# Layer 1 moved to split f32r weights streamed through the parameter rings, with a new step schedule and a new split of work between engines

A Trainium2 kernel in raw Bass, reviewed for correctness before it was run.

## The reference

~~~python
import numpy as np
import jax
import jax.numpy as jnp
def _softmax(x, axis=-1):
    return jax.nn.softmax(x, axis=axis)
def _gelu(x):
    return jax.nn.gelu(x, approximate=True)
def _silu(x):
    return jax.nn.silu(x)
def _sigmoid(x):
    return jax.nn.sigmoid(x)
def _layernorm(x, axis=-1, eps=1e-05):
    m = jnp.mean(x, axis=axis, keepdims=True)
    v = jnp.var(x, axis=axis, keepdims=True)
    return (x - m) / jnp.sqrt(v + eps)
def _scatter_add(tgt, idx, src, axis=0):
    return tgt.at[idx].add(src)
def _segment_sum(src, seg, n):
    return jax.ops.segment_sum(src, seg, n)
kernel_name = 'mk_dlrm_tower_d1_rec_r8_cdc325'
def setup_inputs(seed: int=0):
    np.random.seed(seed)
    _w = jnp.asarray
    def _rec_inputs():
        import jax
        import jax.numpy as jnp
        _tk = jax.random.key(seed)
        dense_ctx = jax.random.normal(jax.random.fold_in(_tk, 190), (512, 16), jnp.float32)
        ids = jnp.stack([jax.random.randint(jax.random.fold_in(_tk, 200 + f), (512,), 0, v, jnp.int32) for f, v in enumerate([1000, 125000, 1250, 1250, 1250, 125000, 1000, 125000, 1000, 12500, 12500, 1250, 1000, 1250, 1250, 1250, 12500, 12500, 1250, 1250, 1000, 12500, 1250, 1000, 1250, 1250, 1000, 1000, 1000, 1250, 1250, 12500, 1000, 12500, 1000, 1250, 1250, 1250, 1000, 1250])], axis=1)
        tbl_0 = 0.05 * jax.random.normal(jax.random.fold_in(_tk, 500 + 0), (1000, 64), jnp.float32)
        tbl_1 = 0.05 * jax.random.normal(jax.random.fold_in(_tk, 500 + 1), (125000, 64), jnp.float32)
        tbl_2 = 0.05 * jax.random.normal(jax.random.fold_in(_tk, 500 + 2), (1250, 64), jnp.float32)
        tbl_3 = 0.05 * jax.random.normal(jax.random.fold_in(_tk, 500 + 3), (1250, 64), jnp.float32)
        tbl_4 = 0.05 * jax.random.normal(jax.random.fold_in(_tk, 500 + 4), (1250, 64), jnp.float32)
        tbl_5 = 0.05 * jax.random.normal(jax.random.fold_in(_tk, 500 + 5), (125000, 64), jnp.float32)
        tbl_6 = 0.05 * jax.random.normal(jax.random.fold_in(_tk, 500 + 6), (1000, 64), jnp.float32)
        tbl_7 = 0.05 * jax.random.normal(jax.random.fold_in(_tk, 500 + 7), (125000, 64), jnp.float32)
        tbl_8 = 0.05 * jax.random.normal(jax.random.fold_in(_tk, 500 + 8), (1000, 64), jnp.float32)
        tbl_9 = 0.05 * jax.random.normal(jax.random.fold_in(_tk, 500 + 9), (12500, 64), jnp.float32)
        tbl_10 = 0.05 * jax.random.normal(jax.random.fold_in(_tk, 500 + 10), (12500, 64), jnp.float32)
        tbl_11 = 0.05 * jax.random.normal(jax.random.fold_in(_tk, 500 + 11), (1250, 64), jnp.float32)
        tbl_12 = 0.05 * jax.random.normal(jax.random.fold_in(_tk, 500 + 12), (1000, 64), jnp.float32)
        tbl_13 = 0.05 * jax.random.normal(jax.random.fold_in(_tk, 500 + 13), (1250, 64), jnp.float32)
        tbl_14 = 0.05 * jax.random.normal(jax.random.fold_in(_tk, 500 + 14), (1250, 64), jnp.float32)
        tbl_15 = 0.05 * jax.random.normal(jax.random.fold_in(_tk, 500 + 15), (1250, 64), jnp.float32)
        tbl_16 = 0.05 * jax.random.normal(jax.random.fold_in(_tk, 500 + 16), (12500, 64), jnp.float32)
        tbl_17 = 0.05 * jax.random.normal(jax.random.fold_in(_tk, 500 + 17), (12500, 64), jnp.float32)
        tbl_18 = 0.05 * jax.random.normal(jax.random.fold_in(_tk, 500 + 18), (1250, 64), jnp.float32)
        tbl_19 = 0.05 * jax.random.normal(jax.random.fold_in(_tk, 500 + 19), (1250, 64), jnp.float32)
        tbl_20 = 0.05 * jax.random.normal(jax.random.fold_in(_tk, 500 + 20), (1000, 64), jnp.float32)
        tbl_21 = 0.05 * jax.random.normal(jax.random.fold_in(_tk, 500 + 21), (12500, 64), jnp.float32)
        tbl_22 = 0.05 * jax.random.normal(jax.random.fold_in(_tk, 500 + 22), (1250, 64), jnp.float32)
        tbl_23 = 0.05 * jax.random.normal(jax.random.fold_in(_tk, 500 + 23), (1000, 64), jnp.float32)
        tbl_24 = 0.05 * jax.random.normal(jax.random.fold_in(_tk, 500 + 24), (1250, 64), jnp.float32)
        tbl_25 = 0.05 * jax.random.normal(jax.random.fold_in(_tk, 500 + 25), (1250, 64), jnp.float32)
        tbl_26 = 0.05 * jax.random.normal(jax.random.fold_in(_tk, 500 + 26), (1000, 64), jnp.float32)
        tbl_27 = 0.05 * jax.random.normal(jax.random.fold_in(_tk, 500 + 27), (1000, 64), jnp.float32)
        tbl_28 = 0.05 * jax.random.normal(jax.random.fold_in(_tk, 500 + 28), (1000, 64), jnp.float32)
        tbl_29 = 0.05 * jax.random.normal(jax.random.fold_in(_tk, 500 + 29), (1250, 64), jnp.float32)
        tbl_30 = 0.05 * jax.random.normal(jax.random.fold_in(_tk, 500 + 30), (1250, 64), jnp.float32)
        tbl_31 = 0.05 * jax.random.normal(jax.random.fold_in(_tk, 500 + 31), (12500, 64), jnp.float32)
        tbl_32 = 0.05 * jax.random.normal(jax.random.fold_in(_tk, 500 + 32), (1000, 64), jnp.float32)
        tbl_33 = 0.05 * jax.random.normal(jax.random.fold_in(_tk, 500 + 33), (12500, 64), jnp.float32)
        tbl_34 = 0.05 * jax.random.normal(jax.random.fold_in(_tk, 500 + 34), (1000, 64), jnp.float32)
        tbl_35 = 0.05 * jax.random.normal(jax.random.fold_in(_tk, 500 + 35), (1250, 64), jnp.float32)
        tbl_36 = 0.05 * jax.random.normal(jax.random.fold_in(_tk, 500 + 36), (1250, 64), jnp.float32)
        tbl_37 = 0.05 * jax.random.normal(jax.random.fold_in(_tk, 500 + 37), (1250, 64), jnp.float32)
        tbl_38 = 0.05 * jax.random.normal(jax.random.fold_in(_tk, 500 + 38), (1000, 64), jnp.float32)
        tbl_39 = 0.05 * jax.random.normal(jax.random.fold_in(_tk, 500 + 39), (1250, 64), jnp.float32)
        _rk = jax.random.fold_in(_tk, 7)
        W_top1 = 0.0354441 * jax.random.normal(jax.random.fold_in(_tk, 801), (796, 512), jnp.float32)
        W_top2 = 0.0441942 * jax.random.normal(jax.random.fold_in(_tk, 802), (512, 256), jnp.float32)
        W_top3 = 0.0625 * jax.random.normal(jax.random.fold_in(_tk, 803), (256, 1), jnp.float32)
        b_top1 = jnp.zeros((512,), jnp.float32)
        b_top2 = jnp.zeros((256,), jnp.float32)
        return (dense_ctx, ids, tbl_0, tbl_1, tbl_2, tbl_3, tbl_4, tbl_5, tbl_6, tbl_7, tbl_8, tbl_9, tbl_10, tbl_11, tbl_12, tbl_13, tbl_14, tbl_15, tbl_16, tbl_17, tbl_18, tbl_19, tbl_20, tbl_21, tbl_22, tbl_23, tbl_24, tbl_25, tbl_26, tbl_27, tbl_28, tbl_29, tbl_30, tbl_31, tbl_32, tbl_33, tbl_34, tbl_35, tbl_36, tbl_37, tbl_38, tbl_39, W_top1, b_top1, W_top2, b_top2, W_top3)
    dense_ctx, ids, tbl_0, tbl_1, tbl_2, tbl_3, tbl_4, tbl_5, tbl_6, tbl_7, tbl_8, tbl_9, tbl_10, tbl_11, tbl_12, tbl_13, tbl_14, tbl_15, tbl_16, tbl_17, tbl_18, tbl_19, tbl_20, tbl_21, tbl_22, tbl_23, tbl_24, tbl_25, tbl_26, tbl_27, tbl_28, tbl_29, tbl_30, tbl_31, tbl_32, tbl_33, tbl_34, tbl_35, tbl_36, tbl_37, tbl_38, tbl_39, W_top1, b_top1, W_top2, b_top2, W_top3 = _rec_inputs()
    def _L0_rec_setup():
        import jax, jax.numpy as jnp
        import numpy as np
        B, N, E = (1024, 40, 64)
        P = N * (N - 1) // 2
        def _pair_indices(n):
            row, col = ([], [])
            for i in range(n - 1):
                for j in range(i + 1, n):
                    row.append(i)
                    col.append(j)
            return (np.asarray(row), np.asarray(col))
        key = jax.random.key(seed)
        k1, k2 = jax.random.split(key)
        inputs = jax.random.normal(k1, (B, N, E), dtype=jnp.float32)
        std = float(np.sqrt(2.0 / (E + E)))
        param = jax.random.normal(k2, (E, P, E), dtype=jnp.float32) * std
        return {'inputs': inputs, 'param': param}
    _L0_rec_all = _L0_rec_setup()
    _L0_rec_in = {k: v for k, v in _L0_rec_all.items() if k in ('param',)}
    del _L0_rec_all
    return {'dense_ctx': dense_ctx, 'ids': ids, 'tbl_0': tbl_0, 'tbl_1': tbl_1, 'tbl_2': tbl_2, 'tbl_3': tbl_3, 'tbl_4': tbl_4, 'tbl_5': tbl_5, 'tbl_6': tbl_6, 'tbl_7': tbl_7, 'tbl_8': tbl_8, 'tbl_9': tbl_9, 'tbl_10': tbl_10, 'tbl_11': tbl_11, 'tbl_12': tbl_12, 'tbl_13': tbl_13, 'tbl_14': tbl_14, 'tbl_15': tbl_15, 'tbl_16': tbl_16, 'tbl_17': tbl_17, 'tbl_18': tbl_18, 'tbl_19': tbl_19, 'tbl_20': tbl_20, 'tbl_21': tbl_21, 'tbl_22': tbl_22, 'tbl_23': tbl_23, 'tbl_24': tbl_24, 'tbl_25': tbl_25, 'tbl_26': tbl_26, 'tbl_27': tbl_27, 'tbl_28': tbl_28, 'tbl_29': tbl_29, 'tbl_30': tbl_30, 'tbl_31': tbl_31, 'tbl_32': tbl_32, 'tbl_33': tbl_33, 'tbl_34': tbl_34, 'tbl_35': tbl_35, 'tbl_36': tbl_36, 'tbl_37': tbl_37, 'tbl_38': tbl_38, 'tbl_39': tbl_39, 'W_top1': W_top1, 'b_top1': b_top1, 'W_top2': W_top2, 'b_top2': b_top2, 'W_top3': W_top3, 'L0_rec_param': _L0_rec_in['param']}
def reference(dense_ctx, ids, tbl_0, tbl_1, tbl_2, tbl_3, tbl_4, tbl_5, tbl_6, tbl_7, tbl_8, tbl_9, tbl_10, tbl_11, tbl_12, tbl_13, tbl_14, tbl_15, tbl_16, tbl_17, tbl_18, tbl_19, tbl_20, tbl_21, tbl_22, tbl_23, tbl_24, tbl_25, tbl_26, tbl_27, tbl_28, tbl_29, tbl_30, tbl_31, tbl_32, tbl_33, tbl_34, tbl_35, tbl_36, tbl_37, tbl_38, tbl_39, W_top1, b_top1, W_top2, b_top2, W_top3, L0_rec_param):
    import jax
    import jax.numpy as jnp
    def _L0_rec_ref(inputs, param):
        import jax, jax.numpy as jnp
        import numpy as np
        B, N, E = (1024, 40, 64)
        P = N * (N - 1) // 2
        def _pair_indices(n):
            row, col = ([], [])
            for i in range(n - 1):
                for j in range(i + 1, n):
                    row.append(i)
                    col.append(j)
            return (np.asarray(row), np.asarray(col))
        n = inputs.shape[1]
        rowidx, colidx = _pair_indices(n)
        p = inputs[:, rowidx]
        q = inputs[:, colidx]
        out = jnp.einsum('bie,fie,bif->bi', p, param, q)
        return out[:, None, :]
    e = jnp.stack([tbl_0[ids[:, 0]], tbl_1[ids[:, 1]], tbl_2[ids[:, 2]], tbl_3[ids[:, 3]], tbl_4[ids[:, 4]], tbl_5[ids[:, 5]], tbl_6[ids[:, 6]], tbl_7[ids[:, 7]], tbl_8[ids[:, 8]], tbl_9[ids[:, 9]], tbl_10[ids[:, 10]], tbl_11[ids[:, 11]], tbl_12[ids[:, 12]], tbl_13[ids[:, 13]], tbl_14[ids[:, 14]], tbl_15[ids[:, 15]], tbl_16[ids[:, 16]], tbl_17[ids[:, 17]], tbl_18[ids[:, 18]], tbl_19[ids[:, 19]], tbl_20[ids[:, 20]], tbl_21[ids[:, 21]], tbl_22[ids[:, 22]], tbl_23[ids[:, 23]], tbl_24[ids[:, 24]], tbl_25[ids[:, 25]], tbl_26[ids[:, 26]], tbl_27[ids[:, 27]], tbl_28[ids[:, 28]], tbl_29[ids[:, 29]], tbl_30[ids[:, 30]], tbl_31[ids[:, 31]], tbl_32[ids[:, 32]], tbl_33[ids[:, 33]], tbl_34[ids[:, 34]], tbl_35[ids[:, 35]], tbl_36[ids[:, 36]], tbl_37[ids[:, 37]], tbl_38[ids[:, 38]], tbl_39[ids[:, 39]]], axis=1)
    z = _L0_rec_ref(e, L0_rec_param)
    z = z.reshape(z.shape[0], -1)
    h = jnp.concatenate([z, dense_ctx], axis=1)
    h = jnp.maximum(h @ W_top1 + b_top1, 0.0)
    h = jnp.maximum(h @ W_top2 + b_top2, 0.0)
    y = h @ W_top3
    return y
_drawn_inputs = setup_inputs
def setup_inputs(seed=0):
    import zlib
    import numpy as np
    out = dict(_drawn_inputs(seed))
    spreads = {'b_top1': (0.0, 0.1), 'b_top2': (0.0, 0.1)}
    factors = {}
    for name, (base, spread) in spreads.items():
        noise = np.random.default_rng([zlib.crc32(name.encode()), seed]).standard_normal(out[name].shape)
        drawn = base * np.exp(spread * noise) if base else spread * noise
        out[name] = jnp.asarray(drawn.astype(out[name].dtype))
    for name, factor in factors.items():
        out[name] = (out[name] * factor).astype(out[name].dtype)
    return out
~~~

## The kernel before

This version passed the check below.

~~~python
import numpy as np
import concourse.bass as bass
from concourse import mybir
BATCH, FIELDS, EMB, DENSE = 512, 40, 64, 16
H1, H2 = 512, 256
P = 128
BT = BATCH // P
PAIRS = FIELDS * (FIELDS - 1) // 2
TILES = []
for _k in range(1, FIELDS):
    _ms = list(range((_k + 1) // 2))
    TILES += [(_k, m) for m in (_ms if _k % 2 else _ms[::-1])]
NT = len(TILES)
FIRST_TILE = {k: min(t for t, x in enumerate(TILES) if x[0] == k) for k in range(1, FIELDS)}
LAST_TILE = {k: max(t for t, x in enumerate(TILES) if x[0] == k) for k in range(1, FIELDS)}
SLOTS = NT // 2
QUADS = NT // 4
CHUNK = 16
CHUNKS = NT // CHUNK
ZT = 64
ZB = -(-NT // ZT)
Z_WINDOWS = ZT // 4
DENSE_ROW = 2 * ((NT % ZT) // 4)
def pair_index(i, j):
    return i * (2 * FIELDS - i - 1) // 2 + j - i - 1
def z_row(t, half):
    return P * (t // ZT) + 32 * (t % 4) + 2 * ((t % ZT) // 4) + half
def place_in_slot(t):
    a, b = TILES[t - t % 2][1], TILES[t - t % 2 + 1][1]
    return t % 2 if a <= b else 1 - t % 2
RAW_RING, LO_RING, STACK_RING = 3, 2, 5
G_RING, K_RING, U_RING, PROD_RING = 6, 3, 3, 4
AHEAD = 3
LO_ON_VECTOR = 3
def schedule():
    steps = [("T", 0), ("T", 1)]
    transposed = 2
    for s in range(SLOTS):
        t = 2 * s
        while transposed < FIELDS:
            k = transposed
            lead = 2 if k < 13 else 6
            if t + 1 >= FIRST_TILE[k] - lead and t >= FIRST_TILE[max(k - 1, 1)] - 1 or t + 1 >= FIRST_TILE[k]:
                steps.append(("T", k))
                transposed += 1
            else:
                break
        steps.append(("M", s))
        if s % 2 and s >= 3:
            steps.append(("S", s // 2 - 1))
    return steps
def pool_order():
    order, c = [], LO_ON_VECTOR
    for k in range(FIELDS):
        order.append(("gather", k))
        while c < CHUNKS and k >= TILES[CHUNK * (c - 2)][0] + 2:
            order.append(("lo", c))
            c += 1
    return order + [("lo", x) for x in range(c, CHUNKS)]
def build(nc, tables, ids, param, ident, sel, dense_sel, dense, w1, b1, w2, b2, w3, out):
    f32, f32r, i32 = mybir.dt.float32, mybir.dt.float32r, mybir.dt.int32
    ALU = mybir.AluOpType
    ACT = mybir.ActivationFunctionType
    STEPS = schedule()
    from contextlib import ExitStack
    ctx = ExitStack()
    with ctx:
        def sb(name, shape, dt=f32):
            return ctx.enter_context(nc.sbuf_tensor(name, shape, dt))
        def sem(name):
            return ctx.enter_context(nc.semaphore(name))
        ids_sb = sb("ids_sb", [P, BT, FIELDS], i32)
        ident_sb = sb("ident_sb", [P, P])
        sel_sb = sb("sel_sb", [P, 62])
        dsel_sb = sb("dsel_sb", [DENSE, 32])
        dense_sb = sb("dense_sb", [DENSE, BATCH])
        gathered = sb("gathered", [P, G_RING, BT, EMB])
        twice = sb("twice", [P, 2, BT, 2, EMB])
        e_pairs = sb("e_pairs", [P, FIELDS // 2, BATCH])
        e_hi = sb("e_hi", [P, K_RING, BATCH], f32r)
        e_lo = sb("e_lo", [P, K_RING, BATCH], f32r)
        raw = sb("raw", [P, RAW_RING, CHUNK // 2 * P])
        hi = sb("hi", [P, RAW_RING, CHUNK // 2 * P], f32r)
        lo = sb("lo", [P, LO_RING, CHUNK // 2 * P], f32r)
        stack = sb("stack", [P, STACK_RING, 2, CHUNK // 2 * P], f32r)
        prod = sb("prod", [P, PROD_RING, 2, BATCH])
        z_sb = sb("z_sb", [P, ZB, BATCH])
        w1_sb = sb("w1_sb", [P, ZB, H1])
        w2_sb = sb("w2_sb", [P, H1 // P, H2])
        w3_sb = sb("w3_sb", [P, H2 // P, 1])
        b1_sb = sb("b1_sb", [P, H1 // P])
        b2_sb = sb("b2_sb", [P, H2 // P])
        h1_sb = sb("h1_sb", [P, H1 // P, BATCH])
        h2_sb = sb("h2_sb", [P, H2 // P, BATCH])
        y_sb = sb("y_sb", [1, BATCH])
        psum = ctx.enter_context(nc.psum_tensor("psum", [P, 8, BATCH], f32))
        Z_BANK, T_BANK = 6, 7
        ids_in, const_in, mlp_in = sem("ids_in"), sem("const_in"), sem("mlp_in")
        raw_in = [sem(f"raw_in{i}") for i in range(RAW_RING)]
        lo_in = [sem(f"lo_in{i}") for i in range(STACK_RING)]
        field_in = [sem(f"field_in{i}") for i in range(G_RING)]
        hi_done = sem("hi_done")
        hi_stacked = sem("hi_stacked")
        lo_dve, lo_pool = sem("lo_dve"), sem("lo_pool")
        doubled = sem("doubled")
        transposed = sem("transposed")
        e_pair_done = sem("e_pair_done")
        e_lo_done = sem("e_lo_done")
        u_done = sem("u_done")
        prod_done = sem("prod_done")
        reduced = sem("reduced")
        z_done = sem("z_done")
        h1_mm, h1_act, h1_dve = sem("h1_mm"), sem("h1_act"), sem("h1_dve")
        h2_mm, h2_act, h2_dve = sem("h2_mm"), sem("h2_act"), sem("h2_dve")
        y_mm, y_done, stored = sem("y_mm"), sem("y_done"), sem("stored")
        block = ctx.enter_context(nc.Block())
        def lo_ready(eng, c):
            if c < LO_ON_VECTOR:
                eng.wait_ge(lo_dve, c + 1)
            else:
                eng.wait_ge(lo_pool, c + 1 - LO_ON_VECTOR)
        def moved_out(eng, c):
            if c >= LO_RING:
                b = c - LO_RING
                eng.wait_ge(lo_in[b % STACK_RING], 32 * (b // STACK_RING + 1))
        def slots_of_field(k):
            return LAST_TILE[k] // 2 + 1
        @block.sync
        def _(sp):
            sp.dma_start(ids_sb[:], ids).then_inc(ids_in, 16)
            def load(c):
                if c >= RAW_RING:
                    sp.wait_ge(hi_stacked, c - RAW_RING + 1)
                    lo_ready(sp, c - RAW_RING)
                sp.dma_start(raw[:, c % RAW_RING, :], param[c]).then_inc(raw_in[c % RAW_RING], 16)
            load(0)
            sp.dma_start(ident_sb[:], ident).then_inc(const_in, 16)
            sp.dma_start(sel_sb[:], sel).then_inc(const_in, 16)
            for c in range(1, RAW_RING):
                load(c)
            for c in range(CHUNKS):
                lo_ready(sp, c)
                if c >= STACK_RING:
                    sp.wait_ge(u_done, (c - STACK_RING + 1) * CHUNK // 2)
                for half in range(2):
                    sp.dma_start(stack[P // 2 * (1 - half):P // 2 * (2 - half), c % STACK_RING, half, :].bitcast(f32),
                                 lo[P // 2 * half:P // 2 * (half + 1), c % LO_RING, :].bitcast(f32))\
                      .then_inc(lo_in[c % STACK_RING], 16)
                if c + RAW_RING < CHUNKS:
                    load(c + RAW_RING)
                if c == 4:
                    sp.dma_start(dsel_sb[:], dense_sel).then_inc(mlp_in, 16)
                    sp.dma_start(dense_sb[:], dense).then_inc(mlp_in, 16)
                    sp.dma_start(w1_sb[:], w1).then_inc(mlp_in, 16)
                    sp.dma_start(b1_sb[:], b1).then_inc(mlp_in, 16)
                    sp.dma_start(w2_sb[:], w2).then_inc(mlp_in, 16)
                    sp.dma_start(b2_sb[:], b2).then_inc(mlp_in, 16)
                    sp.dma_start(w3_sb[:], w3).then_inc(mlp_in, 16)
            sp.wait_ge(y_done, 1)
            sp.dma_start(out, y_sb[:]).then_inc(stored, 16)
            sp.wait_ge(stored, 16)
        @block.gpsimd
        def _(pool):
            pool.wait_ge(ids_in, 16)
            for what, n in pool_order():
                if what == "gather":
                    if n >= G_RING:
                        pool.wait_ge(doubled, n - G_RING + 1)
                    for bt in range(BT):
                        pool.indirect_dma_start(
                            out=gathered[:, n % G_RING, bt, :], out_offset=None, in_=tables[n],
                            in_offset=bass.IndirectOffsetOnAxis(ap=ids_sb[:, bt, n:n + 1], axis=0))\
                            .then_inc(field_in[n % G_RING], 16)
                else:
                    pool.wait_ge(hi_done, n + 1)
                    moved_out(pool, n)
                    nc.gpsimd.tensor_tensor(lo[:, n % LO_RING, :], raw[:, n % RAW_RING, :],
                                            hi[:, n % RAW_RING, :].bitcast(f32), ALU.subtract)\
                      .then_inc(lo_pool, 1)
        @block.scalar
        def _(act):
            def split(c):
                act.wait_ge(raw_in[c % RAW_RING], 16 * (c // RAW_RING + 1))
                if c >= RAW_RING:
                    lo_ready(act, c - RAW_RING)
                nc.scalar.copy(hi[:, c % RAW_RING, :], raw[:, c % RAW_RING, :]).then_inc(hi_done, 1)
                if c >= STACK_RING:
                    act.wait_ge(u_done, (c - STACK_RING + 1) * CHUNK // 2)
                for half in range(2):
                    rows = slice(P // 2 * half, P // 2 * (half + 1))
                    last = nc.scalar.copy(stack[rows, c % STACK_RING, half, :], raw[rows, c % RAW_RING, :])
                last.then_inc(hi_stacked, 1)
            for c in range(AHEAD):
                split(c)
            for what, n in STEPS:
                if what == "T":
                    act.wait_ge(field_in[n % G_RING], 16 * BT * (n // G_RING + 1))
                    if n >= 2:
                        act.wait_ge(transposed, n - 1)
                    nc.scalar.copy(twice[:, n % 2, :, :, :], gathered[:, n % G_RING, :, :].rearrange(
                        "p t (o e) -> p t o e", o=1).to_broadcast([P, BT, 2, EMB])).then_inc(doubled, 1)
                    act.wait_ge(transposed, n + 1)
                    if n >= K_RING + 1:
                        act.wait_ge(u_done, slots_of_field(n - K_RING))
                    nc.scalar.copy(e_hi[:, n % K_RING, :], psum[:, T_BANK, :])
                    rows = slice(EMB * (n % 2), EMB * (n % 2 + 1))
                    nc.scalar.copy(e_pairs[rows, n // 2, :], psum[rows, T_BANK, :]).then_inc(e_pair_done, 1)
                elif what == "M" and n % (CHUNK // 2) == 0 and n // (CHUNK // 2) + AHEAD < CHUNKS:
                    split(n // (CHUNK // 2) + AHEAD)
                elif what == "S" and (n + 1) % Z_WINDOWS == 0:
                    act.wait_ge(reduced, n + 1)
                    nc.scalar.copy(z_sb[:, n // Z_WINDOWS, :], psum[:, Z_BANK, :]).then_inc(z_done, 1)
            act.wait_ge(reduced, QUADS + 1)
            nc.scalar.copy(z_sb[:, ZB - 1, :], psum[:, Z_BANK, :]).then_inc(z_done, 1)
            act.wait_ge(mlp_in, 7 * 16)
            for n in range(0, H1 // P, 2):
                act.wait_ge(h1_mm, n + 1)
                nc.scalar.activation(h1_sb[:, n, :], psum[:, n, :], ACT.Relu, bias=b1_sb[:, n:n + 1])\
                  .then_inc(h1_act, 1)
            act.wait_ge(h2_mm, 1)
            nc.scalar.activation(h2_sb[:, 0, :], psum[:, 4, :], ACT.Relu, bias=b2_sb[:, 0:1]).then_inc(h2_act, 1)
            act.wait_ge(y_mm, 1)
            nc.scalar.copy(y_sb[:], psum[0:1, 6, :]).then_inc(y_done, 1)
        @block.vector
        def _(dve):
            for c in range(LO_ON_VECTOR):
                dve.wait_ge(hi_done, c + 1)
                moved_out(dve, c)
                nc.vector.tensor_tensor(lo[:, c % LO_RING, :], raw[:, c % RAW_RING, :],
                                        hi[:, c % RAW_RING, :].bitcast(f32), ALU.subtract).then_inc(lo_dve, 1)
            for what, n in STEPS:
                if what == "T":
                    dve.wait_ge(e_pair_done, n + 1)
                    nc.vector.tensor_tensor(e_lo[:, n % K_RING, :], psum[:, T_BANK, :],
                                            e_hi[:, n % K_RING, :].bitcast(f32), ALU.subtract)\
                      .then_inc(e_lo_done, 1)
                elif what == "M":
                    dve.wait_ge(u_done, n + 1)
                    dve.wait_ge(e_pair_done, TILES[2 * n + 1][0] + 1)
                    if n >= PROD_RING:
                        dve.wait_ge(reduced, (n - PROD_RING) // 2 + 1)
                    m = sorted((TILES[2 * n][1], TILES[2 * n + 1][1]))
                    if m[0] == m[1]:
                        e = e_pairs[:, m[0]:m[0] + 1, :].to_broadcast([P, 2, BATCH])
                    else:
                        e = e_pairs[:, m[0]:m[1] + 1, :]
                    u = 2 * (n % U_RING)
                    nc.vector.tensor_tensor(prod[:, n % PROD_RING, :, :], psum[:, u:u + 2, :], e, ALU.mult)\
                      .then_inc(prod_done, 1)
            dve.wait_ge(mlp_in, 7 * 16)
            for n in range(1, H1 // P, 2):
                dve.wait_ge(h1_mm, n + 1)
                nc.vector.tensor_scalar(h1_sb[:, n, :], psum[:, n, :], b1_sb[:, n:n + 1], 0.0, ALU.add, ALU.max)\
                  .then_inc(h1_dve, 1)
            dve.wait_ge(h2_mm, 2)
            nc.vector.tensor_scalar(h2_sb[:, 1, :], psum[:, 5, :], b2_sb[:, 1:2], 0.0, ALU.add, ALU.max)\
              .then_inc(h2_dve, 1)
        @block.tensor
        def _(pe):
            pe.wait_ge(const_in, 32)
            def transpose_field(k):
                pe.wait_ge(doubled, k + 1)
                if k:
                    pe.wait_ge(e_lo_done, k)
                for bt in range(BT):
                    last = nc.tensor.transpose(psum[:, T_BANK, P * bt:P * (bt + 1)],
                                               twice[:, k % 2, bt, :, :].rearrange("p o e -> p (o e)"), ident_sb[:])
                last.then_inc(transposed, 1)
            def multiply_slot(s):
                if s >= U_RING:
                    pe.wait_ge(prod_done, s - U_RING + 1)
                for t in (2 * s, 2 * s + 1):
                    k = TILES[t][0]
                    c, u = t // CHUNK, t % CHUNK // 2
                    if t % CHUNK == 0:
                        pe.wait_ge(hi_stacked, c + 1)
                        pe.wait_ge(lo_in[c % STACK_RING], 32 * (c // STACK_RING + 1))
                    if t == FIRST_TILE[k]:
                        pe.wait_ge(e_lo_done, k + 1)
                    weights = stack[:, c % STACK_RING, t % 2, P * u:P * (u + 1)]
                    bank = psum[:, 2 * (s % U_RING) + place_in_slot(t), :]
                    nc.tensor.matmul(bank, weights, e_hi[:, k % K_RING, :], start=True, stop=False)
                    last = nc.tensor.matmul(bank, weights, e_lo[:, k % K_RING, :], start=False, stop=True)
                last.then_inc(u_done, 1)
            def reduce_quad(q):
                w = q % Z_WINDOWS
                pe.wait_ge(prod_done, 2 * q + 2)
                if q and w == 0:
                    pe.wait_ge(z_done, q // Z_WINDOWS)
                last_window = Z_WINDOWS - 1 if q < QUADS - QUADS % Z_WINDOWS else QUADS % Z_WINDOWS - 1
                for g in range(4):
                    t = 4 * q + g
                    last = nc.tensor.matmul(psum[32 * g:32 * g + 32, Z_BANK, :], sel_sb[:, 30 - 2 * w:62 - 2 * w],
                                            prod[:, (t // 2) % PROD_RING, place_in_slot(t), :],
                                            start=(w == 0), stop=(w == last_window and (g > 0 or q < QUADS - 1)),
                                            skip_group_check=True)
                last.then_inc(reduced, 1)
            for what, n in STEPS:
                {"T": transpose_field, "M": multiply_slot, "S": reduce_quad}[what](n)
            def layer1(b, last_block):
                for n in range(H1 // P):
                    mm = nc.tensor.matmul(psum[:, n, :], w1_sb[:, b, P * n:P * (n + 1)], z_sb[:, b, :],
                                          start=(b == 0), stop=last_block)
                    if last_block:
                        mm.then_inc(h1_mm, 1)
            pe.wait_ge(mlp_in, 7 * 16)
            pe.wait_ge(prod_done, SLOTS)
            reduce_quad(QUADS - 1)
            nc.tensor.matmul(psum[0:32, Z_BANK, :], dsel_sb[:], dense_sb[:], start=False, stop=True,
                             skip_group_check=True).then_inc(reduced, 1)
            for b in range(ZB):
                pe.wait_ge(z_done, b + 1)
                layer1(b, b == ZB - 1)
            for c in range(H1 // P):
                pe.wait_ge(h1_dve if c % 2 else h1_act, c // 2 + 1)
                for n in range(H2 // P):
                    mm = nc.tensor.matmul(psum[:, 4 + n, :], w2_sb[:, c, P * n:P * (n + 1)], h1_sb[:, c, :],
                                          start=(c == 0), stop=(c == H1 // P - 1))
                    if c == H1 // P - 1:
                        mm.then_inc(h2_mm, 1)
            for c in range(H2 // P):
                pe.wait_ge(h2_dve if c else h2_act, 1)
                mm = nc.tensor.matmul(psum[0:1, 6, :], w3_sb[:, c, :], h2_sb[:, c, :],
                                      start=(c == 0), stop=(c == H2 // P - 1))
            mm.then_inc(y_mm, 1)
def kernel(**inputs):
    import concourse.bacc as bacc
    from concourse.bass_utils import run_bass_kernel_spmd
    x = {k: np.asarray(v) for k, v in inputs.items()}
    pairs = np.array([[pair_index(2 * m + h, k) if 2 * m + h < k else PAIRS for h in range(2)] for k, m in TILES])
    param = x["L0_rec_param"]
    param = np.concatenate([param, np.zeros((EMB, 1, EMB), param.dtype)], axis=1)[:, pairs.reshape(-1), :]
    param = param.reshape(EMB, CHUNKS, CHUNK // 2, 2, P).transpose(1, 3, 0, 2, 4).reshape(CHUNKS, P, CHUNK // 2 * P)
    rows = np.full(ZB * P, PAIRS + DENSE)
    for t in range(NT):
        for h in range(2):
            if pairs[t, h] < PAIRS:
                rows[z_row(t, h)] = pairs[t, h]
    rows[(ZB - 1) * P + DENSE_ROW:(ZB - 1) * P + DENSE_ROW + DENSE] = PAIRS + np.arange(DENSE)
    w1 = x["W_top1"]
    w1 = np.concatenate([w1, np.zeros((1, H1), w1.dtype)])[rows].reshape(ZB, P, H1).transpose(1, 0, 2)
    sel = np.zeros((P, 62), np.float32)
    sel[:EMB, 30] = 1
    sel[EMB:, 31] = 1
    dense_sel = np.zeros((DENSE, 32), np.float32)
    dense_sel[np.arange(DENSE), DENSE_ROW + np.arange(DENSE)] = 1
    arrays = {f"tbl{k}": x[f"tbl_{k}"] for k in range(FIELDS)}
    arrays |= {
        "idx": x["ids"].reshape(BT, P, FIELDS).transpose(1, 0, 2),
        "param": param, "ident": np.eye(P, dtype=np.float32), "sel": sel, "dense_sel": dense_sel,
        "dense": x["dense_ctx"].T, "w1": w1, "b1": x["b_top1"].reshape(H1 // P, P).T,
        "w2": x["W_top2"].reshape(H1 // P, P, H2).transpose(1, 0, 2), "b2": x["b_top2"].reshape(H2 // P, P).T,
        "w3": x["W_top3"].reshape(H2 // P, P, 1).transpose(1, 0, 2),
    }
    arrays = {f"in_{n}": np.ascontiguousarray(a) for n, a in arrays.items()}
    nc = bacc.Bacc("TRN2", target_bir_lowering=False, num_devices=1)
    ap = {n: nc.dram_tensor(n, a.shape, mybir.dt.from_np(a.dtype), kind="ExternalInput").ap() for n, a in arrays.items()}
    y = nc.dram_tensor("out_y", (1, BATCH), mybir.dt.float32, kind="ExternalOutput").ap()
    build(nc, [ap[f"in_tbl{k}"] for k in range(FIELDS)],
          *(ap[f"in_{n}"] for n in ("idx", "param", "ident", "sel", "dense_sel", "dense", "w1", "b1", "w2", "b2", "w3")), y)
    result = run_bass_kernel_spmd(nc, [arrays], core_ids=[0])
    return result.results[0]["out_y"].reshape(BATCH, 1)
~~~

## The change

The first MLP layer should stop running as plain fp32 matmuls. `W_top1` is appended to the parameter stream as four extra chunks, split into high and low f32r parts inside the existing `stack` slots, and multiplied by a matching `z_hi`/`z_lo` pair in three f32r passes. The schedule places the chunk splits (`"W"` steps) between field transposes and products so the first products start sooner. The low part of `e` is now formed before the `e_pairs` copy, so the tensor engine gets its moving operand earlier.

~~~diff
--- before.py
+++ after.py
@@ -18,8 +18,10 @@
 CHUNK = 16
 CHUNKS = NT // CHUNK
 ZT = 64
 ZB = -(-NT // ZT)
+W1_CHUNKS = -(-ZB // 2)
+ALL_CHUNKS = CHUNKS + W1_CHUNKS
 Z_WINDOWS = ZT // 4
 DENSE_ROW = 2 * ((NT % ZT) // 4)
 def pair_index(i, j):
     return i * (2 * FIELDS - i - 1) // 2 + j - i - 1
@@ -30,35 +32,33 @@
     return t % 2 if a <= b else 1 - t % 2
 RAW_RING, LO_RING, STACK_RING = 3, 2, 5
 G_RING, K_RING, U_RING, PROD_RING = 6, 3, 3, 4
 AHEAD = 3
-LO_ON_VECTOR = 3
+LO_ON_VECTOR = 6
+FIRST_CHUNKS = {0: 0, 1: 3, 2: 5, 3: 7}
+def lead(k):
+    return 1 if k < 6 else 3 if k < 9 else 5
 def schedule():
-    steps = [("T", 0), ("T", 1)]
-    transposed = 2
+    steps, k = [], 0
     for s in range(SLOTS):
-        t = 2 * s
-        while transposed < FIELDS:
-            k = transposed
-            lead = 2 if k < 13 else 6
-            if t + 1 >= FIRST_TILE[k] - lead and t >= FIRST_TILE[max(k - 1, 1)] - 1 or t + 1 >= FIRST_TILE[k]:
-                steps.append(("T", k))
-                transposed += 1
-            else:
-                break
+        while k < FIELDS and (k < 2 or 2 * s + 1 >= FIRST_TILE[k] - lead(k)):
+            steps += [("W", c) for c, before in FIRST_CHUNKS.items() if before == k] + [("T", k)]
+            k += 1
+        if s and 2 * s % CHUNK == 0:
+            steps.append(("W", 2 * s // CHUNK + AHEAD))
         steps.append(("M", s))
         if s % 2 and s >= 3:
             steps.append(("S", s // 2 - 1))
-    return steps
+    return steps + [("W", c) for c in range(CHUNKS + AHEAD, ALL_CHUNKS)] + [("S", QUADS - 1)]
 def pool_order():
     order, c = [], LO_ON_VECTOR
     for k in range(FIELDS):
         order.append(("gather", k))
-        while c < CHUNKS and k >= TILES[CHUNK * (c - 2)][0] + 2:
+        while c < CHUNKS and k >= TILES[CHUNK * (c - AHEAD)][0] + 2:
             order.append(("lo", c))
             c += 1
-    return order + [("lo", x) for x in range(c, CHUNKS)]
-def build(nc, tables, ids, param, ident, sel, dense_sel, dense, w1, b1, w2, b2, w3, out):
+    return order + [("lo", x) for x in range(c, ALL_CHUNKS)]
+def build(nc, tables, ids, chunks, ident, sel, dense_sel, dense, b1, w2, b2, w3, out):
     f32, f32r, i32 = mybir.dt.float32, mybir.dt.float32r, mybir.dt.int32
     ALU = mybir.AluOpType
     ACT = mybir.ActivationFunctionType
     STEPS = schedule()
@@ -83,18 +83,19 @@
         hi = sb("hi", [P, RAW_RING, CHUNK // 2 * P], f32r)
         lo = sb("lo", [P, LO_RING, CHUNK // 2 * P], f32r)
         stack = sb("stack", [P, STACK_RING, 2, CHUNK // 2 * P], f32r)
         prod = sb("prod", [P, PROD_RING, 2, BATCH])
-        z_sb = sb("z_sb", [P, ZB, BATCH])
-        w1_sb = sb("w1_sb", [P, ZB, H1])
+        z_hi = sb("z_hi", [P, ZB, BATCH], f32r)
+        z_lo = sb("z_lo", [P, ZB, BATCH], f32r)
         w2_sb = sb("w2_sb", [P, H1 // P, H2])
         w3_sb = sb("w3_sb", [P, H2 // P, 1])
         b1_sb = sb("b1_sb", [P, H1 // P])
         b2_sb = sb("b2_sb", [P, H2 // P])
         h1_sb = sb("h1_sb", [P, H1 // P, BATCH])
         h2_sb = sb("h2_sb", [P, H2 // P, BATCH])
         y_sb = sb("y_sb", [1, BATCH])
         psum = ctx.enter_context(nc.psum_tensor("psum", [P, 8, BATCH], f32))
+        MLP_LOADS = 6
         Z_BANK, T_BANK = 6, 7
         ids_in, const_in, mlp_in = sem("ids_in"), sem("const_in"), sem("mlp_in")
         raw_in = [sem(f"raw_in{i}") for i in range(RAW_RING)]
         lo_in = [sem(f"lo_in{i}") for i in range(STACK_RING)]
@@ -103,14 +104,14 @@
         hi_stacked = sem("hi_stacked")
         lo_dve, lo_pool = sem("lo_dve"), sem("lo_pool")
         doubled = sem("doubled")
         transposed = sem("transposed")
-        e_pair_done = sem("e_pair_done")
+        e_hi_done, e_pair_done = sem("e_hi_done"), sem("e_pair_done")
         e_lo_done = sem("e_lo_done")
         u_done = sem("u_done")
         prod_done = sem("prod_done")
         reduced = sem("reduced")
-        z_done = sem("z_done")
+        z_hi_done, z_lo_done = sem("z_hi_done"), sem("z_lo_done")
         h1_mm, h1_act, h1_dve = sem("h1_mm"), sem("h1_act"), sem("h1_dve")
         h2_mm, h2_act, h2_dve = sem("h2_mm"), sem("h2_act"), sem("h2_dve")
         y_mm, y_done, stored = sem("y_mm"), sem("y_done"), sem("stored")
         block = ctx.enter_context(nc.Block())
@@ -122,18 +123,20 @@
         def moved_out(eng, c):
             if c >= LO_RING:
                 b = c - LO_RING
                 eng.wait_ge(lo_in[b % STACK_RING], 32 * (b // STACK_RING + 1))
+        def block_ends(q):
+            return (q + 1) % Z_WINDOWS == 0 or q == QUADS - 1
         def slots_of_field(k):
             return LAST_TILE[k] // 2 + 1
         @block.sync
         def _(sp):
             sp.dma_start(ids_sb[:], ids).then_inc(ids_in, 16)
             def load(c):
                 if c >= RAW_RING:
-                    sp.wait_ge(hi_stacked, c - RAW_RING + 1)
+                    sp.wait_ge(hi_stacked, min(c - RAW_RING + 1, CHUNKS))
                     lo_ready(sp, c - RAW_RING)
-                sp.dma_start(raw[:, c % RAW_RING, :], param[c]).then_inc(raw_in[c % RAW_RING], 16)
+                sp.dma_start(raw[:, c % RAW_RING, :], chunks[c]).then_inc(raw_in[c % RAW_RING], 16)
             load(0)
             sp.dma_start(ident_sb[:], ident).then_inc(const_in, 16)
             sp.dma_start(sel_sb[:], sel).then_inc(const_in, 16)
             for c in range(1, RAW_RING):
@@ -145,18 +148,19 @@
                 for half in range(2):
                     sp.dma_start(stack[P // 2 * (1 - half):P // 2 * (2 - half), c % STACK_RING, half, :].bitcast(f32),
                                  lo[P // 2 * half:P // 2 * (half + 1), c % LO_RING, :].bitcast(f32))\
                       .then_inc(lo_in[c % STACK_RING], 16)
-                if c + RAW_RING < CHUNKS:
+                if c + RAW_RING < ALL_CHUNKS:
                     load(c + RAW_RING)
-                if c == 4:
+                if c == 8:
                     sp.dma_start(dsel_sb[:], dense_sel).then_inc(mlp_in, 16)
                     sp.dma_start(dense_sb[:], dense).then_inc(mlp_in, 16)
-                    sp.dma_start(w1_sb[:], w1).then_inc(mlp_in, 16)
                     sp.dma_start(b1_sb[:], b1).then_inc(mlp_in, 16)
                     sp.dma_start(w2_sb[:], w2).then_inc(mlp_in, 16)
                     sp.dma_start(b2_sb[:], b2).then_inc(mlp_in, 16)
                     sp.dma_start(w3_sb[:], w3).then_inc(mlp_in, 16)
+            for c in range(CHUNKS + RAW_RING, ALL_CHUNKS):
+                load(c)
             sp.wait_ge(y_done, 1)
             sp.dma_start(out, y_sb[:]).then_inc(stored, 16)
             sp.wait_ge(stored, 16)
         @block.gpsimd
@@ -172,16 +176,23 @@
                             in_offset=bass.IndirectOffsetOnAxis(ap=ids_sb[:, bt, n:n + 1], axis=0))\
                             .then_inc(field_in[n % G_RING], 16)
                 else:
                     pool.wait_ge(hi_done, n + 1)
-                    moved_out(pool, n)
-                    nc.gpsimd.tensor_tensor(lo[:, n % LO_RING, :], raw[:, n % RAW_RING, :],
-                                            hi[:, n % RAW_RING, :].bitcast(f32), ALU.subtract)\
+                    if n < CHUNKS:
+                        moved_out(pool, n)
+                        lo_part, hi_part = lo[:, n % LO_RING, :], hi[:, n % RAW_RING, :]
+                    else:
+                        lo_part, hi_part = stack[:, n % STACK_RING, 1, :], stack[:, n % STACK_RING, 0, :]
+                    nc.gpsimd.tensor_tensor(lo_part, raw[:, n % RAW_RING, :], hi_part.bitcast(f32), ALU.subtract)\
                       .then_inc(lo_pool, 1)
         @block.scalar
         def _(act):
             def split(c):
                 act.wait_ge(raw_in[c % RAW_RING], 16 * (c // RAW_RING + 1))
+                if c >= CHUNKS:
+                    act.wait_ge(u_done, (c - STACK_RING + 1) * CHUNK // 2)
+                    nc.scalar.copy(stack[:, c % STACK_RING, 0, :], raw[:, c % RAW_RING, :]).then_inc(hi_done, 1)
+                    return
                 if c >= RAW_RING:
                     lo_ready(act, c - RAW_RING)
                 nc.scalar.copy(hi[:, c % RAW_RING, :], raw[:, c % RAW_RING, :]).then_inc(hi_done, 1)
                 if c >= STACK_RING:
@@ -189,10 +200,8 @@
                 for half in range(2):
                     rows = slice(P // 2 * half, P // 2 * (half + 1))
                     last = nc.scalar.copy(stack[rows, c % STACK_RING, half, :], raw[rows, c % RAW_RING, :])
                 last.then_inc(hi_stacked, 1)
-            for c in range(AHEAD):
-                split(c)
             for what, n in STEPS:
                 if what == "T":
                     act.wait_ge(field_in[n % G_RING], 16 * BT * (n // G_RING + 1))
                     if n >= 2:
@@ -201,19 +210,18 @@
                         "p t (o e) -> p t o e", o=1).to_broadcast([P, BT, 2, EMB])).then_inc(doubled, 1)
                     act.wait_ge(transposed, n + 1)
                     if n >= K_RING + 1:
                         act.wait_ge(u_done, slots_of_field(n - K_RING))
-                    nc.scalar.copy(e_hi[:, n % K_RING, :], psum[:, T_BANK, :])
+                    nc.scalar.copy(e_hi[:, n % K_RING, :], psum[:, T_BANK, :]).then_inc(e_hi_done, 1)
+                    act.wait_ge(e_lo_done, n + 1)
                     rows = slice(EMB * (n % 2), EMB * (n % 2 + 1))
                     nc.scalar.copy(e_pairs[rows, n // 2, :], psum[rows, T_BANK, :]).then_inc(e_pair_done, 1)
-                elif what == "M" and n % (CHUNK // 2) == 0 and n // (CHUNK // 2) + AHEAD < CHUNKS:
-                    split(n // (CHUNK // 2) + AHEAD)
-                elif what == "S" and (n + 1) % Z_WINDOWS == 0:
-                    act.wait_ge(reduced, n + 1)
-                    nc.scalar.copy(z_sb[:, n // Z_WINDOWS, :], psum[:, Z_BANK, :]).then_inc(z_done, 1)
-            act.wait_ge(reduced, QUADS + 1)
-            nc.scalar.copy(z_sb[:, ZB - 1, :], psum[:, Z_BANK, :]).then_inc(z_done, 1)
-            act.wait_ge(mlp_in, 7 * 16)
+                elif what == "W":
+                    split(n)
+                elif what == "S" and block_ends(n):
+                    act.wait_ge(reduced, n + 1 + (n == QUADS - 1))
+                    nc.scalar.copy(z_hi[:, n // Z_WINDOWS, :], psum[:, Z_BANK, :]).then_inc(z_hi_done, 1)
+            act.wait_ge(mlp_in, MLP_LOADS * 16)
             for n in range(0, H1 // P, 2):
                 act.wait_ge(h1_mm, n + 1)
                 nc.scalar.activation(h1_sb[:, n, :], psum[:, n, :], ACT.Relu, bias=b1_sb[:, n:n + 1])\
                   .then_inc(h1_act, 1)
@@ -222,16 +230,16 @@
             act.wait_ge(y_mm, 1)
             nc.scalar.copy(y_sb[:], psum[0:1, 6, :]).then_inc(y_done, 1)
         @block.vector
         def _(dve):
-            for c in range(LO_ON_VECTOR):
-                dve.wait_ge(hi_done, c + 1)
-                moved_out(dve, c)
-                nc.vector.tensor_tensor(lo[:, c % LO_RING, :], raw[:, c % RAW_RING, :],
-                                        hi[:, c % RAW_RING, :].bitcast(f32), ALU.subtract).then_inc(lo_dve, 1)
             for what, n in STEPS:
-                if what == "T":
-                    dve.wait_ge(e_pair_done, n + 1)
+                if what == "W" and n < LO_ON_VECTOR:
+                    dve.wait_ge(hi_done, n + 1)
+                    moved_out(dve, n)
+                    nc.vector.tensor_tensor(lo[:, n % LO_RING, :], raw[:, n % RAW_RING, :],
+                                            hi[:, n % RAW_RING, :].bitcast(f32), ALU.subtract).then_inc(lo_dve, 1)
+                elif what == "T":
+                    dve.wait_ge(e_hi_done, n + 1)
                     nc.vector.tensor_tensor(e_lo[:, n % K_RING, :], psum[:, T_BANK, :],
                                             e_hi[:, n % K_RING, :].bitcast(f32), ALU.subtract)\
                       .then_inc(e_lo_done, 1)
                 elif what == "M":
@@ -246,9 +254,14 @@
                         e = e_pairs[:, m[0]:m[1] + 1, :]
                     u = 2 * (n % U_RING)
                     nc.vector.tensor_tensor(prod[:, n % PROD_RING, :, :], psum[:, u:u + 2, :], e, ALU.mult)\
                       .then_inc(prod_done, 1)
-            dve.wait_ge(mlp_in, 7 * 16)
+                elif what == "S" and block_ends(n):
+                    b = n // Z_WINDOWS
+                    dve.wait_ge(z_hi_done, b + 1)
+                    nc.vector.tensor_tensor(z_lo[:, b, :], psum[:, Z_BANK, :], z_hi[:, b, :].bitcast(f32),
+                                            ALU.subtract).then_inc(z_lo_done, 1)
+            dve.wait_ge(mlp_in, MLP_LOADS * 16)
             for n in range(1, H1 // P, 2):
                 dve.wait_ge(h1_mm, n + 1)
                 nc.vector.tensor_scalar(h1_sb[:, n, :], psum[:, n, :], b1_sb[:, n:n + 1], 0.0, ALU.add, ALU.max)\
                   .then_inc(h1_dve, 1)
@@ -260,9 +273,9 @@
             pe.wait_ge(const_in, 32)
             def transpose_field(k):
                 pe.wait_ge(doubled, k + 1)
                 if k:
-                    pe.wait_ge(e_lo_done, k)
+                    pe.wait_ge(e_pair_done, k)
                 for bt in range(BT):
                     last = nc.tensor.transpose(psum[:, T_BANK, P * bt:P * (bt + 1)],
                                                twice[:, k % 2, bt, :, :].rearrange("p o e -> p (o e)"), ident_sb[:])
                 last.then_inc(transposed, 1)
@@ -285,9 +298,9 @@
             def reduce_quad(q):
                 w = q % Z_WINDOWS
                 pe.wait_ge(prod_done, 2 * q + 2)
                 if q and w == 0:
-                    pe.wait_ge(z_done, q // Z_WINDOWS)
+                    pe.wait_ge(z_lo_done, q // Z_WINDOWS)
                 last_window = Z_WINDOWS - 1 if q < QUADS - QUADS % Z_WINDOWS else QUADS % Z_WINDOWS - 1
                 for g in range(4):
                     t = 4 * q + g
                     last = nc.tensor.matmul(psum[32 * g:32 * g + 32, Z_BANK, :], sel_sb[:, 30 - 2 * w:62 - 2 * w],
@@ -295,23 +308,30 @@
                                             start=(w == 0), stop=(w == last_window and (g > 0 or q < QUADS - 1)),
                                             skip_group_check=True)
                 last.then_inc(reduced, 1)
             for what, n in STEPS:
-                {"T": transpose_field, "M": multiply_slot, "S": reduce_quad}[what](n)
-            def layer1(b, last_block):
-                for n in range(H1 // P):
-                    mm = nc.tensor.matmul(psum[:, n, :], w1_sb[:, b, P * n:P * (n + 1)], z_sb[:, b, :],
-                                          start=(b == 0), stop=last_block)
-                    if last_block:
-                        mm.then_inc(h1_mm, 1)
-            pe.wait_ge(mlp_in, 7 * 16)
-            pe.wait_ge(prod_done, SLOTS)
-            reduce_quad(QUADS - 1)
+                if what == "T":
+                    transpose_field(n)
+                elif what == "M":
+                    multiply_slot(n)
+                elif what == "S":
+                    reduce_quad(n)
+            pe.wait_ge(mlp_in, MLP_LOADS * 16)
             nc.tensor.matmul(psum[0:32, Z_BANK, :], dsel_sb[:], dense_sb[:], start=False, stop=True,
                              skip_group_check=True).then_inc(reduced, 1)
+            pe.wait_ge(prod_done, SLOTS)
             for b in range(ZB):
-                pe.wait_ge(z_done, b + 1)
-                layer1(b, b == ZB - 1)
+                c = CHUNKS + b // 2
+                pe.wait_ge(lo_pool, c + 1 - LO_ON_VECTOR)
+                pe.wait_ge(z_lo_done, b + 1)
+                for n in range(H1 // P):
+                    at = H1 * (b % 2) + P * n
+                    w_hi, w_lo = (stack[:, c % STACK_RING, part, at:at + P] for part in range(2))
+                    nc.tensor.matmul(psum[:, n, :], w_hi, z_hi[:, b, :], start=(b == 0), stop=False)
+                    nc.tensor.matmul(psum[:, n, :], w_hi, z_lo[:, b, :], start=False, stop=False)
+                    mm = nc.tensor.matmul(psum[:, n, :], w_lo, z_hi[:, b, :], start=False, stop=(b == ZB - 1))
+                    if b == ZB - 1:
+                        mm.then_inc(h1_mm, 1)
             for c in range(H1 // P):
                 pe.wait_ge(h1_dve if c % 2 else h1_act, c // 2 + 1)
                 for n in range(H2 // P):
                     mm = nc.tensor.matmul(psum[:, 4 + n, :], w2_sb[:, c, P * n:P * (n + 1)], h1_sb[:, c, :],
@@ -337,26 +357,28 @@
             if pairs[t, h] < PAIRS:
                 rows[z_row(t, h)] = pairs[t, h]
     rows[(ZB - 1) * P + DENSE_ROW:(ZB - 1) * P + DENSE_ROW + DENSE] = PAIRS + np.arange(DENSE)
     w1 = x["W_top1"]
-    w1 = np.concatenate([w1, np.zeros((1, H1), w1.dtype)])[rows].reshape(ZB, P, H1).transpose(1, 0, 2)
+    w1 = np.concatenate([w1, np.zeros((1, H1), w1.dtype)])[np.append(rows, np.full((2 * W1_CHUNKS - ZB) * P, len(w1)))]
+    w1 = w1.reshape(W1_CHUNKS, 2, P, H1).transpose(0, 2, 1, 3).reshape(W1_CHUNKS, P, 2 * H1)
+    chunks = np.concatenate([param, w1])
     sel = np.zeros((P, 62), np.float32)
     sel[:EMB, 30] = 1
     sel[EMB:, 31] = 1
     dense_sel = np.zeros((DENSE, 32), np.float32)
     dense_sel[np.arange(DENSE), DENSE_ROW + np.arange(DENSE)] = 1
     arrays = {f"tbl{k}": x[f"tbl_{k}"] for k in range(FIELDS)}
     arrays |= {
         "idx": x["ids"].reshape(BT, P, FIELDS).transpose(1, 0, 2),
-        "param": param, "ident": np.eye(P, dtype=np.float32), "sel": sel, "dense_sel": dense_sel,
-        "dense": x["dense_ctx"].T, "w1": w1, "b1": x["b_top1"].reshape(H1 // P, P).T,
+        "chunks": chunks, "ident": np.eye(P, dtype=np.float32), "sel": sel, "dense_sel": dense_sel,
+        "dense": x["dense_ctx"].T, "b1": x["b_top1"].reshape(H1 // P, P).T,
         "w2": x["W_top2"].reshape(H1 // P, P, H2).transpose(1, 0, 2), "b2": x["b_top2"].reshape(H2 // P, P).T,
         "w3": x["W_top3"].reshape(H2 // P, P, 1).transpose(1, 0, 2),
     }
     arrays = {f"in_{n}": np.ascontiguousarray(a) for n, a in arrays.items()}
     nc = bacc.Bacc("TRN2", target_bir_lowering=False, num_devices=1)
     ap = {n: nc.dram_tensor(n, a.shape, mybir.dt.from_np(a.dtype), kind="ExternalInput").ap() for n, a in arrays.items()}
     y = nc.dram_tensor("out_y", (1, BATCH), mybir.dt.float32, kind="ExternalOutput").ap()
     build(nc, [ap[f"in_tbl{k}"] for k in range(FIELDS)],
-          *(ap[f"in_{n}"] for n in ("idx", "param", "ident", "sel", "dense_sel", "dense", "w1", "b1", "w2", "b2", "w3")), y)
+          *(ap[f"in_{n}"] for n in ("idx", "chunks", "ident", "sel", "dense_sel", "dense", "b1", "w2", "b2", "w3")), y)
     result = run_bass_kernel_spmd(nc, [arrays], core_ids=[0])
     return result.results[0]["out_y"].reshape(BATCH, 1)
~~~

## The check

The check is the build for the chip, then a run in the instruction-level simulator with its race detector on. The run must end, and the outputs must be finite and agree with the reference within bounds. The ways it can end:

A. it passes
B. a data race: two accesses to the same memory (SBUF, PSUM or DRAM) that nothing orders, a PSUM bank conflict among them
C. a semaphore race: a wait that different increments can meet, or an increment or clear that is not ordered with a wait and can change what the wait sees
D. deadlock or hang: instructions wait on each other for ever, whether the build finds the cycle, the simulator stops, or the run times out
E. NaN or inf turns up in an output or on the way
F. wrong values: finite, but they differ from the reference by more than the check allows
G. a read of memory that was never written or still holds another tile's data, or an access out of bounds
H. the build refuses the kernel: no space, an operand or instruction that the hardware rules do not allow, or a check of the builder such as low-precision accumulation
I. the chip stops the program with an error

## The review, before the run

Sizes: NT=400, SLOTS=200, QUADS=100, CHUNKS=25, ZB=7, W1_CHUNKS=4, ALL_CHUNKS=29.

**Schedule and deadlock (least trusted).**
- `W` runs 0..3 before T0, T3, T5 and T7. W4..W27 follow at s=8..192, and W28 comes after M199.
- `S` runs 0..98 in the loop, then 99.
- T(n) waits `u_done >= slots_of_field(n-3)`, so that slot must precede T(n) in step order. T4 sits before M1 and needs 1 slot. T6 sits before M3 and needs 2. T8 sits before M6 and needs 5. T9 sits before M7 and needs 6. T10 sits before M10 and needs 8. Later margins grow.
- Every other PE, ACT and DVE wait points to an earlier or the same step. M(n) needs `reduced` from S(n/2-2), issued after M(n-1).

**Pool order.**
- lo(c) follows the gather of field kk+2, with kk = `TILES[16(c-3)][0]`, and needs W(c) at s=8(c-3).
- Transposes ahead of that W satisfy FIRST_TILE[k] <= 16(c-3)+6. From kk=13 up, FIRST_TILE[kk+2] is at least 16(c-3)+8, so only fields through kk+1 are needed, and they are already gathered.
- For lo(6): gathers 0..15 are issued, and T0..T14 precede W6.

**Sync loop.** W(c) needs `load(c)` from iteration c-3, which needs lo(c-3) and `hi_stacked >= c-2`. Both belong to much earlier steps. `load(28)` runs after the loop and needs lo(25), which needs W25 at s=176.

**raw ring.** For chunk 28 the previous holder is 25. `min(..., CHUNKS)` caps `hi_stacked` at its total of 25. `lo_ready(25)` waits `lo_pool >= 20`, which follows the Pool's `hi_done >= 26`, so both readers are finished. `raw_in[1]` reaches 160 = 16*(28//3+1).

**stack reuse.** Chunks 25..28 take slots 0..3, last held by 20..23. ACT waits `u_done` 168, 176, 184 and 192, the ends of those chunks. The Pool writes half 1 only after `hi_done`, so it inherits that order. PE waits `lo_pool` 20..23 of 23 total, which also covers ACT's half 0.

**lo ring.** DVE writes chunks 0..5 and the Pool 6..24. `moved_out(6)` waits on chunk 4's two DMAs, which followed `lo_dve >= 5`.

**T_BANK.** The order is transposes, ACT `e_hi`, DVE `e_lo`, ACT `e_pairs`, next transpose, through `transposed`, `e_hi_done`, `e_lo_done` and `e_pair_done`. No two engines share the bank at once. The product still waits `e_pair_done`.

**e_hi/e_lo ring.** DVE overwrites `e_lo` after `e_hi_done`, which carries ACT's `u_done` wait. Field 0 is never a `k`, so n=3 needs no such wait.

**Z_BANK.** ACT reads at `reduced`, DVE reads after `z_hi_done`, and PE restarts the bank after `z_lo_done`. Seven block ends (15, 31, …, 95, 99) match b+1 up to 7. For q=99 ACT waits 101, which includes the dense matmul.

**Layer 1 banks 0..3.** They are former product banks; `pe.wait_ge(prod_done, SLOTS)` protects them. Each bank has one `start` at b=0 and one `stop` on the last pass at b=6. The PSUM page of the Trainium skill says a starting matmul clears the `has_written` bits of its whole bank on the quadrants it writes; the four groups use four separate banks.

**Layout.** 896 rows plus 128 copies of index 796 (the zero row) make 1024. These reshape to (4,2,128,512) and transpose to (4,128,1024). `H1*(b%2)+P*n` selects block b. Argument order matches `build`.

**Counts and space.** Six MLP loads match `MLP_LOADS`. `z_hi` and `z_lo` occupy exactly the space of the removed `z_sb` and `w1_sb`, so SBUF stays near 200 KiB per partition.

**Numerics.** Only w_lo·z_lo is dropped, a second-order term. Both operands of each matmul are f32r, produced in the same ways as `e_hi`, `e_lo` and `lo`. All 128 rows of each z block are written by the first selection matmuls.

Chances: A 89%, B 3%, C 1%, D 3%, E 0.5%, F 1.5%, G 0.5%, H 1%, I 0.5%.

Forecast: A

## The result

The version passed the check.

## An earlier try

An earlier version of this change deadlocked:

~~~text
DeadlockException: Deadlock detected!
simulate(): machine quiescent with 6 timeline(s) still parked — deadlock:
  core 0 I-1330: parked on SemWait { wait: SyncWait { sync_type: semaphore, id: 117, ant_name: Some("hi_done"), wait_mode: sem_ge_imm, wait_value: Some(4), wait_reg: None }, receive_overhead_ns: 11 }
  core 0 I-2276: parked on SemWait { wait: SyncWait { sync_type: semaphore, id: 121, ant_name: Some("doubled"), wait_mode: sem_ge_imm, wait_value: Some(6), wait_reg: None }, receive_overhead_ns: 12 }
  core 0 I-382: parked on SemWait { wait: SyncWait { sync_type: semaphore, id: 121, ant_name: Some("doubled"), wait_mode: sem_ge_imm, wait_value: Some(6), wait_reg: None }, receive_overhead_ns: 8 }
  core 0 I-71: parked on SemWait { wait: SyncWait { sync_type: semaphore, id: 119, ant_name: Some("lo_dve"), wait_mode: sem_ge_imm, wait_value: Some(3), wait_reg: None }, receive_overhead_ns: 0 }
  core 0 I-870: parked on SemWait { wait: SyncWait { sync_type: semaphore, id: 125, ant_name: Some("e_lo_done"), wait_mode: sem_ge_imm, wait_value: Some(5), wait_reg: None }, receive_overhead_ns: 8 }
[cut]
~~~

From that version to this one:

~~~diff
--- before.py
+++ after.py
@@ -34,7 +34,7 @@
 G_RING, K_RING, U_RING, PROD_RING = 6, 3, 3, 4
 AHEAD = 3
 LO_ON_VECTOR = 6
-FIRST_CHUNKS = {0: 0, 1: 3, 2: 6}
+FIRST_CHUNKS = {0: 0, 1: 3, 2: 5, 3: 7}
 def lead(k):
     return 1 if k < 6 else 3 if k < 9 else 5
 def schedule():
@@ -43,7 +43,7 @@
         while k < FIELDS and (k < 2 or 2 * s + 1 >= FIRST_TILE[k] - lead(k)):
             steps += [("W", c) for c, before in FIRST_CHUNKS.items() if before == k] + [("T", k)]
             k += 1
-        if 2 * s % CHUNK == 0 and 2 * s // CHUNK + AHEAD < ALL_CHUNKS:
+        if s and 2 * s % CHUNK == 0:
             steps.append(("W", 2 * s // CHUNK + AHEAD))
         steps.append(("M", s))
         if s % 2 and s >= 3:
~~~

## Why

**The order of the `W` steps carries the most weight, and the earlier try shows it.** `hi_done` is a plain count. ACT adds one per `split`, and DVE waits `dve.wait_ge(hi_done, n + 1)`. The count names chunk n only if ACT splits the chunks in ascending order.

The earlier text had `FIRST_CHUNKS = {0: 0, 1: 3, 2: 6}` and also added `("W", 3)` at s=0. With `FIRST_TILE` 0, 1, 2, 4, 6, 9 for k=1..6, the steps come out as W0 T0 T1 T2 W1 T3 W3 M0 T4 M1 T5 M2 W2 T6. Chunk 3 is split third.

- In DVE's code order, W3 comes before T4. W3 waits `hi_done` at 4, while ACT's W0, W1 and W3 give only 3.
- In ACT's code order, T4 comes before W2. W2 would give the fourth count. ACT's T4 waits `e_lo_done` at 5, which DVE gives at its own T4, after W3.

So DVE waits for ACT's W2, and ACT waits for DVE's T4. The printed parks agree. `hi_done` 4 can only be DVE, since the Pool starts at chunk 6. The two waits for `doubled` at 6 are PE at T5 and the Pool at gather 11. That leaves `e_lo_done` 5 for ACT. `lo_dve` 3 is the sync engine's loop at c=2. The sixth park is cut.

In this version the order is W0 T0 T1 T2 W1 T3 M0 T4 M1 W2 T5 M2 T6 M3 S0 W3 T7, then W4 at s=8. `if s and 2 * s % CHUNK == 0:` drops the early W3. Each count again means its own chunk. Two places were edited together, so no run shows whether W2 also had to move from T6 to T5.

**Bank 7.** The last reader is now ACT's `e_pairs` copy, not DVE's subtraction. The chain is `transposed`, `e_hi_done`, `e_lo_done`, `e_pair_done`, and PE waits `pe.wait_ge(e_pair_done, k)`. Had that line still waited for `e_lo_done`, the order between ACT's copy and the next transpose would have rested on PE's wait for `doubled` at k + 1, which a later ACT copy raises (not run).

**Bank 6.** ACT reads after `reduced`, DVE after `z_hi_done`, and PE restarts after `z_lo_done`. At the last quad ACT waits `n + 1 + (n == QUADS - 1)` = 101, which includes the dense matmul. With 100 it could have copied before the dense rows were added (not run).

**Rings.** Only 25 chunks raise `hi_stacked`. `min(c - RAW_RING + 1, CHUNKS)` caps the wait of `load(28)` at 25; without it the wait is 26 and never met (not run). `lo_ready(sp, 25)` asks `lo_pool` for 20, and the Pool's subtraction for chunk 25 follows `hi_done` 26, so both readers of `raw` are done. The W1 chunks 25 to 28 reuse stack slots 0 to 3 after `u_done` 168, 176, 184 and 192, the ends of chunks 20 to 23. PE's waits for `lo_pool` run from 20 to 23, and the Pool gives exactly 23.

**Layer 1.** `pe.wait_ge(prod_done, SLOTS)` frees banks 0 to 3. Each bank has one `start` at b=0 and one `stop` at the last pass of b=6. The 896 rows picked from `W_top1` (796 rows) and its appended zero row are padded by 128 further copies of the zero row, and `H1 * (b % 2) + P * n` picks the block.

**Not settled.** The pass shows the outputs within bounds without the low-by-low product, but neither the size of the error nor how much of it the dropped product causes.

## On a chip

The f32r splits rest on how the simulator rounds a ScalarE copy into f32r and multiplies it; no page or run shown says that silicon does the same, so the accuracy on a chip is open. The ordering of the PSUM banks rests on the semaphore waits in the code, and the PSUM page of the Trainium skill says that a chip reports a same-bank, same-quadrant overlap as an error instead of stalling.

## The review in hindsight

The forecast was right. Two statements decided it: "`W` runs 0..3 before T0, T3, T5 and T7. W4..W27 follow at s=8..192" and "Every other PE, ACT and DVE wait points to an earlier or the same step". Both hold when the schedule is expanded, if the dense matmul, which ACT awaits at S99 and PE issues after its last step, is counted with S99. The counts worked with numbers also hold: `hi_stacked` capped at 25, `lo_pool` up to 23, `u_done` 168 to 192, `reduced` 101.

There is one real gap. The review lists the `W` steps in ascending order but does not say that `hi_done`, `hi_stacked` and `lo_dve` depend on it. The first two count ACT's splits and the third DVE's subtractions, while their waits are computed from chunk numbers. The earlier try hung on just that: chunk 3 was placed before chunk 2. The blanket sentence implies the point without showing it, and the `hi_done` wait on DVE deserved a line of its own.

## What to carry to other kernels

When a step list shared by several engines is reordered, expand its first steps by hand and check that every counted semaphore is raised in the order of the index from which its waits are computed. In the earlier try one chunk moved ahead of its predecessor: DVE's wait for the fourth count then came before a step that ACT needed in order to reach that count. When the tail of a loop skips some producers, compare each wait with the total that is ever raised, as the cap on `hi_stacked` does here.
